# A change to a kernel

A Trainium2 kernel in raw Bass. Each change is traced through the code before it is run; then its result is given, and at the end why.

## The inputs

The reference program's inputs, by name, type and shape:

~~~text
L0_attn_hidden_states: float32 [8, 256, 256]
L0_attn_Wq: float32 [2048, 256]
L0_attn_Wk: float32 [512, 256]
L0_attn_Wv: float32 [512, 256]
L0_attn_Wo: float32 [256, 2048]
L0_attn_bo: float32 [256]
L0_ffn_Wg: float32 [8, 256, 256]
L0_ffn_Wu: float32 [8, 256, 256]
L0_ffn_Wd: float32 [8, 256, 256]
L0_ffn_Ga: float32 [2, 256, 64]
L0_ffn_Gb: float32 [2, 64, 256]
L0_ffn_Ua: float32 [2, 256, 64]
L0_ffn_Ub: float32 [2, 64, 256]
L0_ffn_Da: float32 [2, 256, 64]
L0_ffn_Db: float32 [2, 64, 256]
L0_ffn_Wr: float32 [256, 8]
L0_ffn_temperature: float32 [1]
L1_attn_Wq: float32 [256, 192]
L1_attn_Wk: float32 [256, 192]
L1_attn_Wv: float32 [256, 384]
L1_attn_Wa: float32 [256, 6]
L1_attn_Wb: float32 [256, 6]
L1_attn_Wg: float32 [256, 384]
L1_attn_Wo: float32 [384, 256]
L1_attn_conv_wq: float32 [192, 4]
L1_attn_conv_wk: float32 [192, 4]
L1_attn_conv_wv: float32 [384, 4]
L1_attn_A_log: float32 [6]
L1_attn_dt_bias: float32 [6]
L1_attn_norm_weight: float32 [64]
L1_ffn_gate_W: float32 [6, 256]
L1_ffn_W1: float32 [6, 256, 176]
L1_ffn_b1: float32 [6, 176]
L1_ffn_W2: float32 [6, 176, 256]
L1_ffn_b2: float32 [6, 256]
~~~

## The kernel

This version passes the check below. Parts that the changes do not touch are left out, as marked.

~~~python
import math
from contextlib import ExitStack
import concourse.bass as bass
from concourse import mybir
from concourse.alu_op_type import AluOpType as ALU
ACT = mybir.ActivationFunctionType
F32 = mybir.dt.float32
BF16 = mybir.dt.bfloat16
F32R = mybir.dt.float32r
I32 = mybir.dt.int32
AX_X = mybir.AxisListType.X
P = 128
BATCH, SEQ, HID = 8, 256, 256
# ... lines 14 to 24 left out
        def sb(name, shape, dt=F32):
            return ctx.enter_context(nc.sbuf_tensor(name, shape, dt))
# ... lines 27 to 69 left out
        def sb(name, shape, dt=F32):
            return ctx.enter_context(nc.sbuf_tensor("ln_" + name, shape, dt))
# ... lines 72 to 76 left out
        self.xnT = [first_xnT]
# ... lines 78 to 94 left out
    def root(self, act, S):
        nc = self.nc
        nc.scalar.preload_act_table_set("natural_log_exp_and_others")
        act.wait_ge(S["ln_var_ready"], 1)
        nc.scalar.activation(self.lnv[:], self.veps[:], ACT.Ln).then_inc(S["ln_root_ready"], 1)
        act.wait_ge(S["ln_root_ready"], 1)
        nc.scalar.activation(self.r0[:], self.lnv[:], ACT.Exp, scale=-0.5).then_inc(S["ln_root_ready"], 1)
# ... lines 102 to 135 left out
        def sb(name, shape, dt=F32):
            return ctx.enter_context(nc.sbuf_tensor("a_" + name, shape, dt))
        def sem(name):
            return ctx.enter_context(nc.semaphore("a_" + name))
        ps = ctx.enter_context(nc.psum_tensor("a_ps", [P, 8, 512], F32))
# ... lines 141 to 146 left out
        wo = next_weights.raw[:, 1].rearrange("p e c f -> p (e c f)").rearrange("p (h n) -> p h n", n=HID)
# ... lines 148 to 165 left out
        scores_ready, max_ready, exp_ready, probs_ready = [
            sem(s) for s in ("scores_ready", "max_ready", "exp_ready", "probs_ready")]
# ... lines 168 to 381 left out
                    def queries(h):
                        if h > BETWEEN:
                            pe.wait_ge(out_taken, min(GROUP_TILES, h - BETWEEN + 2))
                        project(KV_JOBS + h, h * HD)
                    def scores(h):
                        pe.wait_ge(proj_taken, KV_JOBS + h + 1)
                        for b in range(GROUP_BATCHES):
                            if h >= 1:
                                pe.wait_ge(exp_ready, 2 * (h - 1) + b + 1)
                            q, k = qT[:, h % 2, :], kT[:, h // REP, :]
                            diagonals = ps[:, SC[b], 0:4 * P].rearrange("p (s k) -> p s k", k=P)[:, 0:3:2, :]
                            nc.tensor.matmul(diagonals, r.ident_bf[:], r.causal_bf[:], start=True, stop=False,
                                             skip_group_check=True)
                            nc.tensor.matmul(ps[:, SC[b], 0:P], q[:, chunk(b, 0)], k[:, chunk(b, 0)],
                                             start=False, stop=True, skip_group_check=True)
                            nc.tensor.matmul(ps[:, SC[b], P:QW], q[:, chunk(b, 1)],
                                             k[:, 2 * b * P:(2 * b + 2) * P], start=False, stop=True,
                                             skip_group_check=True).then_inc(scores_ready, 1)
# ... lines 400 to 460 left out
NE, FE, RANK, NLORA = 8, 256, 64, 2
# ... lines 462 to 466 left out
class GateUpWeights:
    def __init__(self, nc, ctx, Wg, Wu):
        self.sources = (Wg, Wu)
        self.raw = ctx.enter_context(nc.sbuf_tensor("gate_up_raw", [P, 2, NE, DC, FE], F32))
# ... lines 471 to 474 left out
def experts(nc, r, ahead, gate_up_weights, Wd, Ga, Gb, Ua, Ub, Da, Db, Wr, temperature):
    with ExitStack() as ctx:
        def sb(name, shape, dt=F32):
            return ctx.enter_context(nc.sbuf_tensor("b_" + name, shape, dt))
        def sem(name):
            return ctx.enter_context(nc.semaphore("b_" + name))
        ps = ctx.enter_context(nc.psum_tensor("b_ps", [P, 8, 512], F32))
# ... lines 482 to 491 left out
        silu, product = [
            raw[:, 0].rearrange("p e c f -> p (e c f)")[:, k * FC * GROUP:(k + 1) * FC * GROUP].rearrange(
                "p (m t) -> p m t", t=GROUP) for k in range(2)]
        TE = [P, GROUP_TILES, NE]
        z, zone, ez, dist, zw, fb = [sb(s, TE) for s in ("z", "zone", "ez", "dist", "zw", "fb")]
        eq, key, first, second, rest, raw_w = [sb(s, TE) for s in ("eq", "key", "first", "second", "rest", "raw_w")]
# ... lines 498 to 584 left out
        wd = before_rounds.enter_context(nc.sbuf_tensor("b_wd", [P, NE, FC, HID], F32))
# ... lines 586 to 838 left out
DH, DK, DV = 6, 32, 64
KEYS, VALS = DH * DK, DH * DV
TAPS = 4
SUB = 16
BLOCKS = P // SUB
HALVES = SEQ // P
UNITS = DH * HALVES
# ... lines 846 to 854 stand in the diff
    NAMES = "ln_chained ln_var_ready ln_r0_ready ln_xn_ready ln_turned ln_copied ln_summed"
    def __init__(self, nc, ctx):
        def sb(name, shape):
            return ctx.enter_context(nc.sbuf_tensor("all_" + name, shape, F32))
# ... lines 859 to 866 left out
        self.xnT = sb("xnT", [P, DC, TOKENS])
# ... lines 868 to 902 left out
    def root(self, act, part, first, end):
        nc = self.nc
        act.wait_ge(self.var_ready, part + 1)
        nc.scalar.activation(self.lnv[:, first:end], self.veps[:, first:end], ACT.Ln).then_inc(self.r0_ready, 1)
        act.wait_ge(self.r0_ready, 2 * part + 1)
        nc.scalar.activation(self.r0[:, first:end], self.lnv[:, first:end], ACT.Exp, scale=-0.5
                             ).then_inc(self.r0_ready, 1)
# ... lines 910 to 935 left out
EARLY_TILES = 3 * GROUP_TILES
# ... lines 937 to 948 left out
def at(name, b, v):
    return b * PER_BATCH[name] + v
def delta(nc, r, n, w_q, w_k, w_v, w_a, w_b, w_g, w_o, conv_q, conv_k, conv_v, a_log, dt_bias, norm_weight):
    with ExitStack() as ctx:
        def sb(name, shape, dt=F32):
            return ctx.enter_context(nc.sbuf_tensor("c_" + name, shape, dt))
        def sem(name):
            return ctx.enter_context(nc.semaphore("c_" + name))
        ps = ctx.enter_context(nc.psum_tensor("c_ps", [P, 8, 512], F32))
        win = sb("win", [P, DC, 2 * KEYS + VALS])
        wgate = sb("wgate", [P, DC, VALS])
        wab = sb("wab", [P, DC, 2 * DH])
        wo = sb("wo", [P, VALS // P, HID])
        taps = sb("taps", [P, len(JOBS), TAPS])
# ... lines 963 to 968 stand in the diff
        head_ones = sb("head_ones", [P, P])
        own = sb("own", [P, DH, DV])
        ident2 = sb("ident2", [P, HALVES, P])
        urep = sb("urep", [P, SUB, UNITS, SUB])
        inv = sb("inv", [P, UNITS, SUB + 1])
        xnT = n.xnT
# ... lines 975 to 978 left out
        chan = sb("chan", [P, len(JOBS), SEQ])
        square = sb("square", [P, QK_JOBS, SEQ])
        a_all = sb("a_all", [P, DH, SEQ])
        kq = sb("kq", [P, 2, 2, SEQ])
        g_all = sb("g_all", [P, 2, P])
        gates_loaded, loaded, masks = [sem(x) for x in ("gates_loaded", "loaded", "masks")]
        S = {x: sem(x) for x in PER_BATCH}
        def load_weights(sp):
            def row(a, m):
                return a.rearrange("(a n) -> a n", a=1).to_broadcast([P, m])
            for dst, src in ((wab[:, :, 0:DH], w_a.rearrange("(c p) n -> p c n", p=P)),
# ... lines 990 to 1000 stand in the diff
                     (normw[0:DV, :], norm_weight.rearrange("(v a) -> v a", a=1)),
                     (normw[DV:P, :], norm_weight.rearrange("(v a) -> v a", a=1))]
            for dst, src in loads:
                sp.dma_start(dst, src).then_inc(loaded, 16)
            assert len(loads) == LOADS
# ... lines 1006 to 1016 stand in the diff
                                    pattern=[[-DK, P // DK], [0, DK]], channel_multiplier=1).then_inc(masks, 1)
            pool.wait_ge(masks, 2)
            nc.gpsimd.affine_select(out=blocks[:], in_=blocks[:], compare_op=ALU.is_ge, fill=0.0, base=SUB - 1,
                                    pattern=[[SUB, BLOCKS]], channel_multiplier=-1)
            nc.gpsimd.affine_select(out=head_ones[:], in_=head_ones[:], compare_op=ALU.is_ge, fill=0.0,
                                    base=DK - 1, pattern=[[DK, P // DK], [0, DK]],
                                    channel_multiplier=-1).then_inc(masks, 1)
# ... lines 1024 to 1030 stand in the diff
                 ).then_inc(signal, 16)
    for h in range(DH):
        rows = slice((h % 4) * DK, (h % 4 + 1) * DK)
        cols = slice(h * P, (h + 1) * P)
        sp.dma_start(g_all[rows, h // 4, :], g_dram[batch, cols].to_broadcast([DK, P])).then_inc(signal, 16)
SPREADS = 16 * (1 + DH)
class Channels:
    def __init__(self, nc, S, ps, banks, win, taps, chan, square, xnT):
        self.nc, self.S, self.ps, self.banks = nc, S, ps, banks
        self.win, self.taps, self.chan, self.square, self.xnT = win, taps, chan, square, xnT
# ... lines 1041 to 1045 left out
    def job(self, pe, b, j):
        nc, S = self.nc, self.S
        col, m = JOBS[j]
        if self.banks[j // 2] in self.banks[0:j // 2]:
            pe.wait_ge(S["conv_step"], at("conv_step", b, (TAPS - 1) * 2 * (self.banks.index(self.banks[j // 2]) + 1)))
        for c in range(DC):
            mm = nc.tensor.matmul(self.place(j), self.win[:, c, col:col + m], self.xnT[:, c, b * SEQ:(b + 1) * SEQ],
                                  start=(c == 0), stop=(c == DC - 1))
        mm.then_inc(S["job_ready"], 1)
    def tap(self, act, b, j):
        m = JOBS[j][1]
        act.wait_ge(self.S["job_ready"], at("job_ready", b, self.through(j)))
        self.nc.scalar.activation(self.chan[0:m, j, :], self.place(j), ACT.Copy,
                                  scale=self.taps[0:m, j, TAPS - 1:TAPS]).then_inc(self.S["tap_ready"], 1)
# ... lines 1060 to 1069 left out
    def silu(self, act, b, j):
        m = JOBS[j][1]
        act.wait_ge(self.S["conv_step"], at("conv_step", b, (TAPS - 1) * (j + 1)))
        self.nc.scalar.activation(self.chan[0:m, j, :], self.chan[0:m, j, :], ACT.Silu
                                  ).then_inc(self.S["silu_done"], 1)
    def squares(self, pool, b, j):
        m = JOBS[j][1]
# ... lines 1077 to 1083 stand in the diff
    blocks, even_neg, odd_neg, off_blocks, head_ones, own, ident2, urep, inv = consts
    with ExitStack() as ctx:
        def sb(name, shape, dt=F32):
            return ctx.enter_context(nc.sbuf_tensor("cd_" + name, shape, dt))
# ... lines 1088 to 1097 left out
        ab_ready, a_pre, exps_ready, a_in, a_ready, aT_ready, chained, scanned, stored, rate = [
# ... lines 1099 to 1105 stand in the diff
                load_weights(sp)
                sp.wait_ge(scanned, BATCH + 1)
                sp.dma_start(a_dram.rearrange("b (h t) -> h b t", h=DH),
                             aT[:].rearrange("h (b k) p -> h b (k p)", b=BATCH)).then_inc(stored, 16)
# ... lines 1110 to 1114 left out
            def _(act):
# ... lines 1116 to 1124 left out
                act.wait_ge(a_pre, 1)
# ... lines 1126 to 1139 stand in the diff
                make_masks(pool)
                pool.wait_ge(loaded, 16 * LOADS)
# ... lines 1142 to 1146 left out
            def _(pe):
                pe.wait_ge(gates_loaded, 16 * GATE_LOADS)
                for g in range(GROUPS):
# ... lines 1150 to 1157 left out
                    if g + 2 < GROUPS:
# ... lines 1159 to 1172 stand in the diff
                def link(ins):
# ... lines 1174 to 1227 left out
                dve.wait_ge(scanned, BATCH)
                nc.vector.memset(aT[:, :, 0:1], 0.0).then_inc(scanned, 1)
                for q in range(CONVS // 2, CONVS):
# ... lines 1231 to 1237 stand in the diff
            return ctx.enter_context(nc.sbuf_tensor("cb_" + name, shape, dt))
        WIDE = DV + DK
        SET = VALS + WIDE
        WIDES = (DH - 1) * WIDE
        rnorm = sb("rnorm", [P, QK_JOBS, SEQ])
# ... lines 1243 to 1250 left out
        aq = sb("aq", [P, 2, UNITS, 2, P])
# ... lines 1252 to 1260 left out
        ms = sb("ms", [P, HALVES, DH, 1])
        oT = r.first_xnT[:].rearrange("p c t -> p (c t)")[:, 0:HALVES * VALS].rearrange(
# ... lines 1263 to 1269 stand in the diff
        LAST = BATCH - 1
        channels = Channels(nc, S, ps, JOB_BANKS, win, taps, chan, square, xnT)
        def head_cols(h):
            return slice(h * DV, (h + 1) * DV)
        def half_cols(k):
            return slice(k * P, (k + 1) * P)
        def rights(s):
            if s:
# ... lines 1278 to 1292 stand in the diff
            eng.tensor_tensor(
# ... lines 1294 to 1298 left out
        def run(b, f, *args):
            if 0 <= b < BATCH:
                f(b, *args)
        def inside(b):
            return 0 <= b < BATCH
        with nc.Block() as block:
            @block.sync
            def _(sp):
                for c in range(1, BATCH):
                    m = c - 1
                    sp.wait_ge(S["e_ready"], at("e_ready", m, DH))
                    sp.wait_ge(S["kqg_ready"], at("kqg_ready", m, 2))
                    spread_decays(nc, sp, a_dram, g_dram, a_all, g_all, slice(c, c + 1), S["a_spread"])
# ... lines 1312 to 1320 stand in the diff
                    if m >= 2:
                        pool.wait_ge(S["o_ready"], at("o_ready", m - 2, 2))
                    for hs in range(2):
                        nc.gpsimd.tensor_tensor(kqg[:, m % 2, hs], kq[:, hs, :, P:SEQ],
                                                g_all[:, hs:hs + 1, :].to_broadcast([P, 2, P]), ALU.mult
                                                ).then_inc(S["kqg_ready"], 1)
# ... lines 1327 to 1338 left out
                def inverses(m):
                    pool.wait_ge(S["inv_step"], at("inv_step", m, 2 * (SUB - 1)))
                    if m >= 1:
                        pool.wait_ge(S["y_ready"], at("y_ready", m - 1, 2))
# ... lines 1343 to 1350 stand in the diff
            def _(dve):
                def scan(m, h):
# ... lines 1353 to 1361 left out
                def keys_by_token(m):
                    dve.wait_ge(S["klast_ready"], at("klast_ready", m, 1))
                    dve.wait_ge(S["kg_ready"], at("kg_ready", m, 2))
                    nc.vector.tensor_tensor(ktok[:, m % 2], ps[:, K_BANK, 0:KEYS].rearrange("p (h k) -> p h k", h=DH),
# ... lines 1366 to 1371 stand in the diff
                        nc.vector.scalar_tensor_tensor(aq[:, m % 2, h * HALVES + k], src,
                                                       beta[:, m * HALVES + k, h:h + 1],
                                                       E[:, h, k:k + 1, :].to_broadcast([P, 2, P]),
                                                       ALU.mult, ALU.mult).then_inc(S["aq_ready"], 1)
# ... lines 1376 to 1461 left out
                def convolve(c, first, to):
                    for q in range(first, to):
# ... lines 1464 to 1471 stand in the diff
                        n.normalise(dve, r.x, 0, n.RING)
                    if d == LAST:
# ... lines 1474 to 1494 stand in the diff
                    run(m, column_product, 1)
# ... lines 1496 to 1532 left out
                    run(m, column_sum, 10)
                    run(s, keep_state)
# ... lines 1535 to 1559 stand in the diff
                        n.sum_batches(dve, 2)
            @block.scalar
            def _(act):
                def gate_silu(m, k):
                    act.wait_ge(S["gates_ready"], at("gates_ready", m, k + 1))
                    if m >= 2:
                        act.wait_ge(S["gated"], at("gated", m - 2, 1))
# ... lines 1567 to 1582 stand in the diff
                def values_by_token(m, k):
                    act.wait_ge(S["vT_ready"], at("vT_ready", m, k + 1))
                    if k == 0:
                        nc.scalar.copy(right[:, m % 2, 0, 0:VALS], ps[:, V_BANKS[0], 0:VALS]
                                       ).then_inc(S["v_ready"], 1)
# ... lines 1588 to 1636 left out
                def root(d):
                    act.wait_ge(S["eps_added"], at("eps_added", d, 1))
                    nc.scalar.activation(ms[:], ms[:], ACT.Ln).then_inc(S["root_ready"], 1)
                    act.wait_ge(S["root_ready"], at("root_ready", d, 1))
                    nc.scalar.activation(ms[:], ms[:], ACT.Exp, scale=-0.5).then_inc(S["root_ready"], 1)
                def copy_oT(d, half):
# ... lines 1643 to 1656 stand in the diff
                            channels.tap(act, c, j)
                    for q in range(PAIRS + 1):
                        run(s, copy_n, q)
                    if d == LAST:
# ... lines 1661 to 1668 stand in the diff
                    for q in range(PAIRS + 1, 3 * PAIRS):
                        run(s, copy_n, q)
                    run(s, copy_y, 0)
                    for j in (2, 3):
# ... lines 1673 to 1727 stand in the diff
                        pe.wait_ge(S["n_copied"], at("n_copied", m - 1, 7))
                    rows = KEYS - P
# ... lines 1730 to 1742 left out
                def turn_low(m, p):
                    pe.wait_ge(S["aq_ready"], at("aq_ready", m, (10, 12, 12)[p]))
                    if p == 2:
                        pe.wait_ge(S["ktok_ready"], at("ktok_ready", m, 1))
                    for u in range(2 * HALVES):
                        mm = nc.tensor.transpose(ps[:, L_BANKS[p], u * P:(u + 1) * P],
                                                 aq[:, m % 2, p * 2 * HALVES + u, 0, :], r.ident[:])
                    mm.then_inc(S["lT_ready"], 1)
                def gates(m, k):
                    pe.wait_ge(S["l_ready"], at("l_ready", m, k + 2))
                    tokens = slice(m * SEQ + k * P, m * SEQ + (k + 1) * P)
                    for c in range(DC):
                        mm = nc.tensor.matmul(ps[:, GATE_BANKS[k], 0:VALS], xnT[:, c, tokens], wgate[:, c, :],
# ... lines 1756 to 1780 stand in the diff
                        pe.wait_ge(S["n_copied"], at("n_copied", b, PAIRS + p + 1))
                    for k in range(2 * HALVES):
# ... lines 1783 to 1786 left out
                                              start=True, stop=True)
# ... lines 1788 to 1801 stand in the diff
                        pe.wait_ge(S["y_copied"], at("y_copied", b, s + 1))
                        pe.wait_ge(S["n_copied"], at("n_copied", b, PAIRS))
# ... lines 1804 to 1827 left out
                def outputs(b, half):
                    if not half and b + 1 < BATCH:
                        pe.wait_ge(S["v_ready"], at("v_ready", b + 1, 1))
                    if half:
                        for hs, cols in HEAD_SETS:
                            nc.tensor.matmul(ps[:, O_BANKS[1], cols], kqg[:, b % 2, hs, 1, :], state[:, cols],
                                             start=(hs == 0), stop=False, skip_group_check=True)
# ... lines 1835 to 1846 stand in the diff
                                                 of[:, c * P:(c + 1) * P], r.ident[:])
                    mm.then_inc(S["oT_ready"], 1)
                def project_out(d, half):
                    pe.wait_ge(S["oT_copied"], at("oT_copied", d, half + 1))
                    if not half and d + 3 < BATCH:
                        pe.wait_ge(S["conv_step"], at("conv_step", d + 3, (TAPS - 1) * QK_JOBS))
                    elif not half:
                        pe.wait_ge(S["out_added"], at("out_added", d - 1, 2))
                    for c in range(VALS // P):
# ... lines 1856 to 1875 stand in the diff
# ... lines 1876 to 1878 left out
                    if d == LAST:
# ... lines 1880 to 1915 stand in the diff
# ... lines 1916 to 1923 left out
def routed(nc, r, n, packed, w_gate, out):
    with ExitStack() as ctx:
        def sb(name, shape, dt=F32):
            return ctx.enter_context(nc.sbuf_tensor("d_" + name, shape, dt))
        def sem(name):
            return ctx.enter_context(nc.semaphore("d_" + name))
        ps = ctx.enter_context(nc.psum_tensor("d_ps", [P, 8, 512], F32))
        HIDDEN, OUT = (0, 1, 2, 3), (4, 5)
        gate_w = sb("gate_w", [P, DC, EXPERTS])
        xnT, sums = n.xnT, n.sums
        BE = [1, BATCH, EXPERTS]
        rank_of, index_of = sb("rank_of", [1, 1, EXPERTS]), sb("index_of", [1, 1, EXPERTS])
        prob, eq, key, picked, rest, part = [sb(x, BE) for x in ("prob", "eq", "key", "picked", "rest", "part")]
# ... lines 1937 to 1947 left out
        S = {x: sem(x) for x in names}
# ... lines 1949 to 2154 left out
~~~

## The check

Each version is built for the chip and then run in the instruction-level simulator with its race detector on. The run must end, and the outputs must be finite and agree with the reference within bounds. A version can fail by a data race, a semaphore race, a deadlock, NaN or inf, wrong values, a read of memory that it has not written, or a refusal by the build. The simulator fills memory that was never written with NaN and refuses most reads of bytes that still belong to an earlier tile.

## Change 1, to the kernel above

~~~diff
--- before.py
+++ after.py
@@ -846,9 +846,8 @@
 SET0 = 4 * DV
 GATES = VALS + 2 * DH
 RMS_EPS = 1e-5
-JOBS = ((0, P), (KEYS, P), (P, KEYS - P), (KEYS + P, KEYS - P),
-        (2 * KEYS, P), (2 * KEYS + P, P), (2 * KEYS + 2 * P, P))
-QK_JOBS = 4
+JOBS = tuple((j * P, P) for j in range((2 * KEYS + VALS) // P))
+QK_JOBS = 2 * KEYS // P
 ATANH_TERMS = 8
 class NormAll:
     RING = 8
@@ -963,6 +962,7 @@
         dtb = sb("dtb", [P, 1, DH])
         neg_rate = sb("neg_rate", [P, 1, DH])
         normw = sb("normw", [P, 1])
+        qk_scale = sb("qk_scale", [P, 1])
         blocks = sb("blocks", [P, BLOCKS])
         even_neg, odd_neg = sb("even_neg", [P, 1]), sb("odd_neg", [P, 1])
         off_blocks = sb("off_blocks", [P, 1, P])
@@ -990,11 +990,13 @@
                              (wab[:, :, DH:], w_b.rearrange("(c p) n -> p c n", p=P)),
                              (dtb[:, 0, :], row(dt_bias, DH)), (neg_rate[:, 0, :], row(a_log, DH))):
                 sp.dma_start(dst, src).then_inc(gates_loaded, 16)
-            loads = [(win[:, :, 0:KEYS], w_q.rearrange("(c p) n -> p c n", p=P)),
-                     (win[:, :, KEYS:2 * KEYS], w_k.rearrange("(c p) n -> p c n", p=P)),
+            loads = [(win[:, :, 0:P], w_q[:, 0:P].rearrange("(c p) n -> p c n", p=P)),
+                     (win[:, :, P:2 * P], w_k[:, 0:P].rearrange("(c p) n -> p c n", p=P)),
+                     (win[:, :, 2 * P:P + KEYS], w_q[:, P:KEYS].rearrange("(c p) n -> p c n", p=P)),
+                     (win[:, :, P + KEYS:2 * KEYS], w_k[:, P:KEYS].rearrange("(c p) n -> p c n", p=P)),
                      (win[:, :, 2 * KEYS:], w_v.rearrange("(c p) n -> p c n", p=P)),
                      (taps[:, 0, :], conv_q[0:P, :]), (taps[:, 1, :], conv_k[0:P, :]),
-                     (taps[0:KEYS - P, 2, :], conv_q[P:KEYS, :]), (taps[0:KEYS - P, 3, :], conv_k[P:KEYS, :]),
+                     (taps[0:KEYS - P, 2, :], conv_q[P:KEYS, :]), (taps[KEYS - P:P, 2, :], conv_k[P:KEYS, :]),
                      (taps[:, QK_JOBS:, :], conv_v.rearrange("(j p) n -> p j n", p=P)),
                      (wgate[:], w_g.rearrange("(c p) n -> p c n", p=P)),
                      (wo[:], w_o.rearrange("(c p) n -> p c n", p=P)),
@@ -1006,11 +1008,14 @@
         def make_masks(pool):
             nc.gpsimd.memset(blocks[:], 1.0)
             nc.gpsimd.memset(head_ones[:], 1.0)
+            nc.gpsimd.memset(qk_scale[:], 1.0)
             nc.gpsimd.memset(kq[:], 0.0)
             nc.gpsimd.memset(g_all[:], 0.0)
             nc.gpsimd.memset(state[:], 0.0)
             nc.gpsimd.memset(inv[:, :, 0:1], 1.0).then_inc(masks, 1)
             pool.wait_ge(masks, 1)
+            nc.gpsimd.affine_select(out=qk_scale[:], in_=qk_scale[:], compare_op=ALU.is_ge, fill=float(DK),
+                                    base=P - KEYS, pattern=[[0, 1]], channel_multiplier=1)
             nc.gpsimd.affine_select(out=blocks[:], in_=blocks[:], compare_op=ALU.is_ge, fill=0.0, base=0,
                                     pattern=[[-SUB, BLOCKS]], channel_multiplier=1)
             nc.gpsimd.affine_select(out=head_ones[:], in_=head_ones[:], compare_op=ALU.is_ge, fill=0.0, base=0,
@@ -1024,7 +1029,7 @@
         decays(nc, r, n, ps, S, win, wo, normw, taps, chan, square, a_all, g_all, xnT, wab, dtb, neg_rate, beta, a_dram,
                g_dram, gates_loaded, loaded, masks, load_weights, make_masks,
                (blocks, even_neg, odd_neg, off_blocks, head_ones, own, ident2, urep, inv))
-        batches(nc, r, n, ps, S, win, wgate, wo, taps, blocks, even_neg, odd_neg, off_blocks, head_ones, own,
+        batches(nc, r, n, ps, S, win, wgate, wo, taps, qk_scale, blocks, even_neg, odd_neg, off_blocks, head_ones, own,
                 ident2, urep, inv, xnT, beta, a_dram, g_dram, state, chan, square, kq, a_all, g_all)
 def spread_decays(nc, sp, a_dram, g_dram, a_all, g_all, batch, signal):
     sp.dma_start(a_all[:].rearrange("p h t -> p (h t)"), a_dram[batch].to_broadcast([P, DH * SEQ])
@@ -1077,7 +1082,7 @@
         pool.wait_ge(self.S["silu_done"], at("silu_done", b, j + 1))
         self.nc.gpsimd.tensor_tensor(self.square[0:m, j, :], self.chan[0:m, j, :], self.chan[0:m, j, :], ALU.mult
                                      ).then_inc(self.S["square_ready"], 1)
-LOADS, GATE_LOADS = 12, 4
+LOADS, GATE_LOADS = 14, 4
 CONVS = len(JOBS) * (TAPS - 1)
 def decays(nc, r, n, ps, S, win, wo, normw, taps, chan, square, a_all, g_all, xnT, wab, dtb, neg_rate, beta_all, a_dram,
            g_dram, gates_loaded, loaded, masks, load_weights, make_masks, consts):
@@ -1099,7 +1104,7 @@
             sem(x) for x in ("ab_ready", "a_pre", "exps_ready", "a_in", "a_ready", "aT_ready", "chained", "scanned",
                              "stored", "rate")]
         AB, ROWS = 4, (0, 1, 2, 3)
-        first = Channels(nc, S, ps, (5, 6, 7, 5), win, taps, chan, square, xnT)
+        first = Channels(nc, S, ps, (5, 6, 7), win, taps, chan, square, xnT)
         with nc.Block() as block:
             @block.sync
             def _(sp):
@@ -1126,14 +1131,11 @@
                 nc.scalar.activation(u[:], u[:], ACT.Exp, scale=-1.0).then_inc(exps_ready, 1)
                 nc.scalar.activation(beta_all[:], ab[:, :, DH:], ACT.Exp, scale=-1.0).then_inc(exps_ready, 1)
                 act.wait_ge(loaded, 16 * LOADS)
-                for j in range(len(JOBS) - 1):
+                for j in range(len(JOBS)):
                     first.tap(act, 0, j)
                 act.wait_ge(a_in, 1)
                 nc.scalar.activation(decay[:], poly[:], ACT.Exp).then_inc(a_ready, 1)
-                first.silu(act, 0, 0)
-                first.silu(act, 0, 1)
-                first.tap(act, 0, len(JOBS) - 1)
-                for j in range(2, len(JOBS)):
+                for j in range(len(JOBS)):
                     first.silu(act, 0, j)
             @block.gpsimd
             def _(pool):
@@ -1159,14 +1161,13 @@
                         n.turn(pe, ps, r.ident, g + 2)
                 mm.then_inc(ab_ready, 1)
                 pe.wait_ge(loaded, 16 * LOADS)
-                for j in range(len(JOBS) - 1):
+                for j in range(len(JOBS)):
                     first.job(pe, 0, j)
                 pe.wait_ge(a_ready, 1)
                 for t in range(TILES):
                     col = (t % GROUP_TILES) * P
                     mm = nc.tensor.transpose(ps[0:DH, ROWS[t // GROUP_TILES], col:col + P], decay[:, t, :], r.ident[:])
                 mm.then_inc(aT_ready, 1)
-                first.job(pe, 0, len(JOBS) - 1)
             @block.vector
             def _(dve):
                 done = [0]
@@ -1231,7 +1232,7 @@
                     first.conv(dve, 0, q)
         end_of_round(nc, [gates_loaded, loaded, masks, ab_ready, a_pre, exps_ready, a_in, a_ready, aT_ready, chained, scanned,
                           stored, rate] + list(n.sems))
-def batches(nc, r, n, ps, S, win, wgate, wo, taps, blocks, even_neg, odd_neg, off_blocks, head_ones, own,
+def batches(nc, r, n, ps, S, win, wgate, wo, taps, qk_scale, blocks, even_neg, odd_neg, off_blocks, head_ones, own,
             ident2, urep, inv, xnT, beta, a_dram, g_dram, state, chan, square, kq, a_all, g_all):
     with ExitStack() as ctx:
         def sb(name, shape, dt=F32):
@@ -1263,7 +1264,7 @@
             "p (k c t) -> p k c t", k=HALVES, t=P)
         n.start = 0
         NORM_BANKS, N_BANKS, SCORE_BANKS, K_BANK, V_BANKS = (0, 1), (2, 3, 4), (0, 1), 2, (3, 4)
-        L_BANKS, SET_BANKS, O_BANKS, JOB_BANKS, GATE_BANKS = (0, 1, 2), (5, 6), (3, 5), (7, 7, 4, 0), (1, 2)
+        L_BANKS, SET_BANKS, O_BANKS, JOB_BANKS, GATE_BANKS = (0, 1, 2), (5, 6), (3, 5), (7, 7, 4), (2, 6)
         PAIRS = DH // 2
         TURNED_BANKS, DONE_BANK = (5, 6), 7
         STEPS = 4
@@ -1278,15 +1279,18 @@
                 return [(h, 1, slice(h * WIDE, (h + 1) * WIDE)) for h in range(DH - 1)]
             return [(h, 0, head_cols(h)) for h in range(DH)] + [(DH - 1, 1, slice(VALS, SET))]
         WIDTHS = (SET, WIDES)
+        HALF_ROWS = (slice(0, P // 2), slice(P // 2, P))
         HEAD_SETS = ((0, slice(0, SET0)), (1, slice(SET0, VALS)))
         def wides(t):
             return t[:, 0:WIDES].rearrange("p (h w) -> p h w", w=WIDE)
-        def normalise_channels(engine, eng, b, j, sem_name):
-            m = JOBS[j][1]
+        REST = KEYS - P
+        QUERIES, KEYS_AT = ((0, 0, P, 0, 1), (2, 0, REST, 1, 1)), ((1, 0, P, 0, 0), (2, REST, P, 1, 0))
+        def normalise_channels(engine, eng, b, part, sem_name):
+            j, first, end, hs, kind = part
             engine.wait_ge(S["rnorm_ready"], at("rnorm_ready", b, j + 1))
             if b >= 1:
                 engine.wait_ge(S["kT_ready"], at("kT_ready", b - 1, 1))
-            eng.tensor_tensor(kq[0:m, j // 2, 1 - j % 2, :], chan[0:m, j, :], rnorm[0:m, j, :],
+            eng.tensor_tensor(kq[0:end - first, hs, kind, :], chan[first:end, j, :], rnorm[first:end, j, :],
                               ALU.mult).then_inc(S[sem_name], 1)
         def spread_inverse(eng, p, sem_name):
             us = slice(p * 2 * HALVES, (p + 1) * 2 * HALVES)
@@ -1312,9 +1316,10 @@
                 sp.wait_ge(S["a_spread"], at("a_spread", BATCH, 0))
             @block.gpsimd
             def _(pool):
-                def kept_keys(m):
-                    for j in (0, 2):
-                        normalise_channels(pool, nc.gpsimd, m, j, "kq_pool")
+                def queries(m):
+                    for part in QUERIES:
+                        normalise_channels(pool, nc.gpsimd, m, part, "kq_pool")
+                def decayed_keys(m):
                     pool.wait_ge(S["kq_pool"], at("kq_pool", m, 2))
                     pool.wait_ge(S["kq_vector"], at("kq_vector", m, 2))
                     pool.wait_ge(S["a_spread"], at("a_spread", m + 1, 0))
@@ -1343,8 +1348,9 @@
                     for p in range(1, PAIRS):
                         spread_inverse(nc.gpsimd, p, "td_pool")
                 for t in range(BATCH + 2):
-                    run(t, kept_keys)
+                    run(t, queries)
                     run(t - 2, gated_outputs)
+                    run(t, decayed_keys)
                     run(t + 1, all_squares)
                     run(t, inverses)
             @block.vector
@@ -1366,6 +1372,7 @@
                                             klast[:].to_broadcast([P, DH, DK]), ALU.mult
                                             ).then_inc(S["ktok_ready"], 1)
                 def products(m, h):
+                    dve.wait_ge(S["e_ready"], at("e_ready", m, h + 1))
                     dve.wait_ge(S["scores_ready"], at("scores_ready", m, h + 1))
                     for k in range(HALVES):
                         src = ps[:, SCORE_BANKS[h % 2], k * 2 * P:(k + 1) * 2 * P].rearrange("p (c t) -> p c t", c=2)
@@ -1464,8 +1471,11 @@
                         channels.conv(dve, c, q)
                 for t in range(BATCH + 2):
                     c, m, s, d = t + 1, t, t - 1, t - 2
-                    for h in range(DH):
-                        run(m, scan, h)
+                    for part in KEYS_AT:
+                        if inside(m):
+                            normalise_channels(dve, nc.vector, m, part, "kq_vector")
+                    run(m, scan, 0)
+                    run(m, scan, 1)
                     if s == LAST:
                         n.statistics(dve, r.x, 0, 0, EARLY_TILES)
                         n.newton(dve, 0, 0, EARLY_TILES)
@@ -1474,21 +1484,21 @@
                         n.normalise(dve, r.x, n.RING, EARLY_TILES)
                         n.sum_batches(dve, 0)
                         n.sum_batches(dve, 1)
-                    run(m, last_decays)
-                    for j in (1, 3):
-                        if inside(m):
-                            normalise_channels(dve, nc.vector, m, j, "kq_vector")
                     run(m, products, 0)
                     run(c, convolve, 0, 1)
                     run(m, products, 1)
-                    run(c, convolve, 1, 3)
+                    run(c, convolve, 1, 2)
+                    run(m, scan, 2)
+                    run(m, scan, 3)
                     run(m, products, 2)
-                    run(c, convolve, 3, 4)
+                    run(c, convolve, 2, 4)
                     run(m, products, 3)
-                    run(c, convolve, 4, 5)
+                    run(m, scan, 4)
+                    run(m, scan, 5)
                     run(m, products, 4)
-                    run(c, convolve, 5, 6)
+                    run(c, convolve, 4, 6)
                     run(m, products, 5)
+                    run(m, last_decays)
                     run(m, fold_even)
                     run(m, fold_odd)
                     run(m, shuffles)
@@ -1535,25 +1545,23 @@
                     run(m, column_product, 11)
                     run(c, convolve, 13, 14)
                     run(m, column_sum, 11)
-                    run(c, convolve, 14, 15)
                     run(m, column_product, 12)
                     run(s, second_values)
                     run(m, column_sum, 12)
                     run(s, mean_square, 0)
                     run(m, column_product, 13)
+                    run(c, convolve, 14, 15)
+                    run(m, column_sum, 13)
                     run(c, convolve, 15, 16)
-                    run(m, column_sum, 13)
-                    run(c, convolve, 16, 17)
                     run(m, column_product, 14)
-                    run(c, convolve, 17, 18)
-                    run(m, column_sum, 14)
-                    run(c, convolve, 18, 19)
-                    run(m, column_product, 15)
                     run(d, add_out, 0)
                     run(d, add_out, 1)
+                    run(m, column_sum, 14)
+                    run(c, convolve, 16, 17)
+                    run(m, column_product, 15)
                     run(s, mean_square, 1)
                     run(m, column_sum, 15)
-                    run(c, convolve, 19, 21)
+                    run(c, convolve, 17, 18)
                     run(m, first_inverse)
                     run(s, add_epsilon)
                     if d == LAST:
@@ -1567,16 +1575,19 @@
                     nc.scalar.activation(gate[:, m % 2, k].rearrange("p h v -> p (h v)"),
                                          ps[:, GATE_BANKS[k], 0:VALS], ACT.Silu).then_inc(S["gate_taken"], 1)
                 def norm_ln(m, j):
-                    rows = JOBS[j][1]
-                    act.wait_ge(S["norms_ready"], at("norms_ready", m, 2 * (j // 2) + 2))
-                    nc.scalar.activation(rnorm[0:rows, j, :],
-                                         ps[0:rows, NORM_BANKS[j // 2], (j % 2) * SEQ:(j % 2 + 1) * SEQ],
-                                         ACT.Ln, scale=float(DK) if j % 2 == 0 else 1.0).then_inc(S["ln_ready"], 1)
+                    act.wait_ge(S["norms_ready"], at("norms_ready", m, min(2 * (j // 2) + 2, QK_JOBS)))
+                    nc.scalar.activation(rnorm[:, j, :],
+                                         ps[:, NORM_BANKS[j // 2], (j % 2) * SEQ:(j % 2 + 1) * SEQ],
+                                         ACT.Ln, scale=(float(DK), 1.0, qk_scale[:])[j]).then_inc(S["ln_ready"], 1)
                 def norm_exp(m, j):
-                    rows = JOBS[j][1]
                     act.wait_ge(S["ln_ready"], at("ln_ready", m, j + 1))
-                    nc.scalar.activation(rnorm[0:rows, j, :], rnorm[0:rows, j, :], ACT.Exp, scale=-0.5
+                    nc.scalar.activation(rnorm[:, j, :], rnorm[:, j, :], ACT.Exp, scale=-0.5
                                          ).then_inc(S["rnorm_ready"], 1)
+                def norm_roots(m):
+                    for j in range(QK_JOBS):
+                        norm_ln(m, j)
+                    for j in range(QK_JOBS):
+                        norm_exp(m, j)
                 def channels_free(c):
                     act.wait_ge(S["kq_pool"], at("kq_pool", c - 1, 2))
                     act.wait_ge(S["kq_vector"], at("kq_vector", c - 1, 2))
@@ -1643,14 +1654,10 @@
                     act.wait_ge(S["oT_ready"], at("oT_ready", d, half + 1))
                     nc.scalar.copy(oT[:, half].rearrange("p c t -> p (c t)"), ps[:, TURNED_BANKS[half], 0:VALS]
                                    ).then_inc(S["oT_copied"], 1)
+                nc.scalar.preload_act_table_set("natural_log_exp_and_others")
+                norm_roots(0)
                 for t in range(BATCH + 2):
                     c, m, s, d = t + 1, t, t - 1, t - 2
-                    nc.scalar.preload_act_table_set("natural_log_exp_and_others")
-                    run(d, root)
-                    for j in range(QK_JOBS):
-                        run(m, norm_ln, j)
-                    for j in range(QK_JOBS):
-                        run(m, norm_exp, j)
                     run(c, channels_free)
                     for j in (0, 1):
                         if inside(c):
@@ -1661,8 +1668,6 @@
                         n.copy(act, ps, 0)
                     run(d, copy_oT, 0)
                     run(d, copy_oT, 1)
-                    if s == LAST:
-                        n.root(act, 0, 0, EARLY_TILES)
                     if d == LAST:
                         n.copy(act, ps, 1)
                         n.copy(act, ps, 2)
@@ -1673,55 +1678,59 @@
                         if inside(c):
                             channels.tap(act, c, j)
                     run(s, copy_y, 1)
+                    if inside(c):
+                        channels.silu(act, c, 0)
+                        channels.silu(act, c, 1)
                     run(m, second_keys)
                     run(m, values_by_token, 0)
                     run(m, values_by_token, 1)
                     if inside(c):
-                        channels.silu(act, c, 0)
-                        channels.silu(act, c, 1)
+                        channels.silu(act, c, 2)
                         channels.tap(act, c, 4)
                         channels.tap(act, c, 5)
                     run(s, solved_keys)
                     run(s, copy_wkT)
                     run(s, squares, 0)
                     run(s, save_output, 0)
-                    if inside(c):
-                        channels.tap(act, c, 6)
-                        channels.silu(act, c, 2)
-                        channels.silu(act, c, 3)
+                    if inside(c) or inside(s):
+                        nc.scalar.preload_act_table_set("natural_log_exp_and_others")
+                    run(c, norm_roots)
                     run(s, squares, 1)
                     run(s, save_output, 1)
+                    run(s, root)
+                    if s == LAST:
+                        n.root(act, 0, 0, EARLY_TILES)
+                    run(m, gate_silu, 0)
+                    run(m, gate_silu, 1)
                     if inside(c):
-                        channels.silu(act, c, 4)
-                    run(m, gate_silu, 0)
-                    if inside(c):
-                        channels.silu(act, c, 5)
-                        channels.silu(act, c, 6)
-                    run(m, gate_silu, 1)
+                        for j in range(QK_JOBS, len(JOBS)):
+                            channels.silu(act, c, j)
             @block.tensor
             def _(pe):
                 def norms(m, j):
-                    rows = JOBS[j][1]
                     pe.wait_ge(S["square_ready"], at("square_ready", m, j + 1))
-                    if j == 0:
-                        pe.wait_ge(S["conv_step"], at("conv_step", m, CONVS))
-                    if j == 2 and m >= 1:
-                        pe.wait_ge(S["gate_taken"], at("gate_taken", m - 1, 1))
-                    nc.tensor.matmul(ps[0:rows, NORM_BANKS[j // 2], (j % 2) * SEQ:(j % 2 + 1) * SEQ],
-                                     head_ones[0:rows, 0:rows], square[0:rows, j, :], start=True, stop=True
+                    if m >= 1:
+                        pe.wait_ge(S["l_ready"], at("l_ready", m - 1, j // 2 + 1))
+                    nc.tensor.matmul(ps[:, NORM_BANKS[j // 2], (j % 2) * SEQ:(j % 2 + 1) * SEQ],
+                                     head_ones[:], square[:, j, :], start=True, stop=True
                                      ).then_inc(S["norms_ready"], 1)
-                def scores(m, h):
-                    rows = slice((h % 4) * DK, (h % 4 + 1) * DK)
-                    if h == 0:
+                def all_norms(m):
+                    for j in range(QK_JOBS):
+                        norms(m, j)
+                def scores(m, first):
+                    if first == 0:
                         pe.wait_ge(S["kq_pool"], at("kq_pool", m, 2))
                         pe.wait_ge(S["kq_vector"], at("kq_vector", m, 2))
-                    if h >= 2:
-                        pe.wait_ge(S["aq_ready"], at("aq_ready", m, HALVES * (h - 1)))
+                    else:
+                        pe.wait_ge(S["aq_ready"], at("aq_ready", m, HALVES * first))
                     for k in range(HALVES):
-                        mm = nc.tensor.matmul(ps[:, SCORE_BANKS[h % 2], k * 2 * P:(k + 1) * 2 * P],
-                                              kq[rows, h // 4, 0, half_cols(k)], kq[rows, h // 4, :, half_cols(k)],
-                                              start=True, stop=True)
-                    mm.then_inc(S["scores_ready"], 1)
+                        for h in (first, first + 1):
+                            rows = slice((h % 4) * DK, (h % 4 + 1) * DK)
+                            mm = nc.tensor.matmul(ps[:, SCORE_BANKS[h % 2], k * 2 * P:(k + 1) * 2 * P],
+                                                  kq[rows, h // 4, 0, half_cols(k)],
+                                                  kq[rows, h // 4, :, half_cols(k)], start=True, stop=True)
+                            if k == HALVES - 1:
+                                mm.then_inc(S["scores_ready"], 1)
                 def turn_keys(m):
                     pe.wait_ge(S["kqg_ready"], at("kqg_ready", m, 2))
                     if m >= 1:
@@ -1756,25 +1765,24 @@
                                               start=(c == 0), stop=(c == DC - 1))
                     mm.then_inc(S["gates_ready"], 1)
                 def job(c, j):
-                    m = c - 1
+                    if j == 0:
+                        pe.wait_ge(S["conv_step"], at("conv_step", c - 1, (TAPS - 1) * 4))
                     if j == 0 and c >= 4:
                         pe.wait_ge(S["out_added"], at("out_added", c - 4, 2))
                     if j == 4:
-                        pe.wait_ge(S["v_ready"], at("v_ready", m, 3))
-                    if j == 6:
-                        pe.wait_ge(S["l_ready"], at("l_ready", m, 1))
+                        pe.wait_ge(S["v_ready"], at("v_ready", c - 1, 3))
                     channels.job(pe, c, j)
                 def n_product(b, q):
                     kind, p = divmod(q, PAIRS)
                     if q == 0:
                         pe.wait_ge(S["td_vector"], at("td_vector", b, 1))
-                        pe.wait_ge(S["gate_taken"], at("gate_taken", b, 2))
+                        pe.wait_ge(S["gate_taken"], at("gate_taken", b, 1))
                     elif kind == 0:
                         pe.wait_ge(S["td_pool"], at("td_pool", b, p))
                     if q == 1 and b >= 1:
                         pe.wait_ge(S["saved"], at("saved", b - 1, 1))
                     if q == 2 and b + 1 < BATCH:
-                        pe.wait_ge(S["conv_step"], at("conv_step", b + 1, (TAPS - 1) * 6))
+                        pe.wait_ge(S["conv_step"], at("conv_step", b + 1, CONVS))
                     if kind:
                         pe.wait_ge(S["n_copied"], at("n_copied", b, q - 2))
                     if kind == 2:
@@ -1788,14 +1796,16 @@
                     mm.then_inc(S["n_ready"], 1)
                 def multiply(s, mat, src, signal):
                     for h, half, cols in rights(s):
-                        mm = nc.tensor.matmul(ps[:, SET_BANKS[s], cols], mat[:, h * HALVES + half, :],
-                                              src[:, cols], start=True, stop=True)
+                        for rows in HALF_ROWS:
+                            mm = nc.tensor.matmul(ps[rows, SET_BANKS[s], cols], mat[:, h * HALVES + half, rows],
+                                                  src[:, cols], start=True, stop=True)
                     mm.then_inc(S[signal], 1)
                 def solve_blocks(b, s):
                     if b >= 1:
                         pe.wait_ge(S["oT_copied"], at("oT_copied", b - 1, s + 1))
                     pe.wait_ge(S["v_ready"], at("v_ready", b, 3))
                     pe.wait_ge(S["kg_ready"], at("kg_ready", b, 2))
+                    pe.wait_ge(S["gate_taken"], at("gate_taken", b, 2))
                     multiply(s, tdT, right[:, b % 2, s], "y_ready")
                 def step(b, k, s):
                     if k == 0:
@@ -1835,12 +1845,15 @@
                         pe.wait_ge(S["x1_ready"], at("x1_ready", b, 1))
                     for h in range(DH):
                         src = x1[:, head_cols(h)] if half else y[:, 0, head_cols(h)]
-                        mm = nc.tensor.matmul(ps[:, O_BANKS[half], head_cols(h)],
-                                              aq[:, b % 2, h * HALVES + half, 1, :], src, start=not half, stop=True,
-                                              skip_group_check=bool(half))
+                        for rows in HALF_ROWS:
+                            mm = nc.tensor.matmul(ps[rows, O_BANKS[half], head_cols(h)],
+                                                  aq[:, b % 2, h * HALVES + half, 1, rows], src, start=not half,
+                                                  stop=True, skip_group_check=bool(half))
                     mm.then_inc(S["o_ready"], 1)
                 def turn_out(d, half):
                     pe.wait_ge(S["o_done"], at("o_done", d, 1))
+                    if half and d + 1 < BATCH:
+                        pe.wait_ge(S["gate_taken"], at("gate_taken", d + 1, 2))
                     of = o[:, half].rearrange("p h v -> p (h v)")
                     for c in range(VALS // P):
                         mm = nc.tensor.transpose(ps[:, TURNED_BANKS[half], c * P:(c + 1) * P],
@@ -1856,20 +1869,17 @@
                         mm = nc.tensor.matmul(ps[:, DONE_BANK, half * HID:(half + 1) * HID], oT[:, half, c, :], wo[:, c, :],
                                               start=(c == 0), stop=(c == VALS // P - 1))
                     mm.then_inc(S["out_ready"], 1)
+                all_norms(0)
                 for t in range(BATCH + 2):
                     c, m, s, d = t + 1, t, t - 1, t - 2
-                    for j in range(QK_JOBS):
-                        run(m, norms, j)
                     run(c, job, 0)
                     run(c, job, 1)
+                    run(m, scores, 0)
                     run(s, n_product, 0)
-                    run(m, scores, 0)
                     run(s, n_product, 1)
-                    run(m, scores, 1)
                     run(s, n_product, 2)
                     run(m, scores, 2)
                     run(s, n_product, 3)
-                    run(m, scores, 3)
                     if d == LAST:
                         pe.wait_ge(S["saved"], at("saved", LAST, 2))
                         n.turn(pe, ps, r.ident, 0)
@@ -1880,36 +1890,34 @@
                         n.turn(pe, ps, r.ident, 2)
                     run(s, n_product, 4)
                     run(m, scores, 4)
-                    run(s, n_product, 5)
-                    run(m, scores, 5)
-                    for q in range(2 * PAIRS, 3 * PAIRS):
+                    for q in range(PAIRS + 2, 3 * PAIRS):
                         run(s, n_product, q)
                     run(s, solve_blocks, 0)
+                    run(s, solve_blocks, 1)
                     run(c, job, 2)
                     run(c, job, 3)
-                    run(s, solve_blocks, 1)
                     run(m, turn_keys)
                     run(s, step, 0, 0)
+                    run(s, step, 0, 1)
                     run(m, turn_values, 0)
-                    run(s, step, 0, 1)
                     run(m, turn_values, 1)
                     run(s, step, 1, 0)
+                    run(s, step, 1, 1)
                     run(m, turn_low, 0)
-                    run(s, step, 1, 1)
                     run(m, turn_low, 1)
                     run(s, step, 2, 0)
+                    run(s, step, 2, 1)
                     run(m, turn_low, 2)
-                    run(s, step, 2, 1)
                     run(c, job, 4)
                     run(s, step, 3, 0)
+                    run(s, step, 3, 1)
                     run(c, job, 5)
-                    run(s, step, 3, 1)
                     run(s, new_state)
                     run(d, project_out, 0)
                     run(s, turn_solved_keys)
                     run(s, outputs, 0)
+                    run(c, all_norms)
                     run(s, known)
-                    run(c, job, 6)
                     run(d, project_out, 1)
                     run(s, outputs, 1)
                     run(m, gates, 0)
~~~

### Trace

1. Hunks in order.
- JOBS becomes six (j*128, 128) entries and QK_JOBS becomes 3.
- `qk_scale` [P,1] is added.
- The loads repack `win` and `taps`.
- `make_masks` fills `qk_scale`, which is passed to `batches`.
- LOADS becomes 14; `first` uses banks (5,6,7); the seventh job is dropped.
- JOB_BANKS becomes (7,7,4), GATE_BANKS becomes (2,6); HALF_ROWS, QUERIES and KEYS_AT are added.
- Pool: `kept_keys` splits into `queries` and `decayed_keys`.
- Vector: key normalisation moves first, scans interleave with products, and convolve steps are renumbered to 18.
- Scalar: `norm_roots`, `root(s)`, `n.root` and the silus move.
- Tensor: norms move to the previous iteration, scores go in pairs, and the waits on `l_ready`, `gate_taken` and `conv_step` change.

2. Is the packing right? KEYS=192 and VALS=384, so there are 768/128 = 6 jobs. `win` columns are 0:128 q, 128:256 k, 256:320 q rest, 320:384 k rest, then v. `taps` row 2 holds q in partitions 0:64 and k in 64:128. The old 12 loads become 14, which agrees with LOADS.

3. Is `qk_scale` correct? The affine value is p-64, so partitions 0..63 take fill 32 and 64..127 keep 1.0: q rest, then k rest. The memset precedes the `inv` memset that raises `masks`, and the select stands behind `pool.wait_ge(masks, 1)`. It is read only in `batches`, after the block of `decays`. A [P,1] fp32 scale is a legal pointer operand.

4. Is the part operand legal? `(2, REST, P, 1, 0)` gives inputs `chan[64:128]` and `rnorm[64:128]` and output `kq[0:64,1,0]`. Both SBUF inputs start at partition 64, the same quadrant, which the Trainium skill's VectorE page asks for. The old indices (j//2, 1-j%2) give the same four destinations.

5. Norms and scores. `norms(m,j)` waits `l_ready` at m-1 for 1,1,2, freeing banks 0 and 1. `norm_ln` waits min(2*(j//2)+2, 3) = 2,2,3. Scores 0 wait for both kq counts at 2, which need `rnorm_ready` 3, so the norm banks have been read. Scores 2 and 4 wait `aq_ready` 4 and 8, freeing both score banks.

6. Gates. `gates(m,0)` waits `l_ready` 2 but now writes bank 2, which is `L_BANKS[2]`. Does the third reader end in time? For m=0..6, `all_norms(c)` comes first and needs `square_ready` 3, so silu 2, so `conv_step` 9. Vector issues that step in the omitted stretch, behind `fold_even`, `fold_odd` and `shuffles`. For m=7 the norms are skipped, but the `x1_ready` wait of `outputs(6,1)` still stands ahead of the gates. The reader of L_BANKS is unprinted, so this stays probable rather than closed. Bank 6 is guarded against later writes by the new `gate_taken` waits in `solve_blocks` and `turn_out`.

7. Bank 7. `project_out` still waits `(TAPS - 1) * QK_JOBS`, now 9 where it was 12. Job 3 also sits in bank 7, and its convolve steps are 9..11. Half 0 may therefore write bank 7 while Vector still reads job 3 there. What could order it is `new_state`, ahead of it on the tensor queue, whose waits are left out. A bank conflict is possible here, not proven.

8. Ordinary trips on Scalar, t=0 and t=4. `silu(c,0)` and `silu(c,1)` wait `conv_step` 3 and 6, the second of which is issued after products 4. Scores 4 need `aq_ready` 8 and, at t=4, `n_copied` values made before. `norm_roots(c)` waits on norms, whose squares follow silu 2, earlier on the same queue. `root(s)` waits `eps_added(s)`, which Vector raises at the end of the same iteration. Up to there Vector needs taps 0..5, squares and copies, all ahead of `root(s)`. These trips run.

9. Last trips: t=8, so s=7=LAST, m=8, d=6. Vector runs `if s == LAST:` near the head of the iteration:
 `n.statistics(dve, r.x, 0, 0, EARLY_TILES)`
 `n.newton(dve, 0, 0, EARLY_TILES)`
 and then `n.normalise(dve, r.x, 0, n.RING)`.
Everything for s=7, down to `run(s, add_epsilon)`, stands behind these on Vector's in-order queue.

10. Where does the root estimate for that part come from? `n.root(act, 0, 0, EARLY_TILES)` writes `self.r0[:, first:end]` on Scalar, raising `r0_ready` after waiting `var_ready`. The old place was right after `copy_oT(d, 1)`, needing only statistics and early work. The new place is after `run(s, save_output, 1)` and `run(s, root)`.

11. Following Scalar at t=8: `root(7)` runs `act.wait_ge(S["eps_added"], at("eps_added", d, 1))` with d=7. Its increment comes from Vector's `add_epsilon(7)`, at the end of t=8. Scalar cannot reach `n.root` before that.

12. Can Vector pass `newton` and `normalise` without `r0`? Their bodies (in lines 868 to 902) are left out. A Newton refinement of an inverse root starts from the estimate, and only `root` is shown writing `r0`. The normalisation needs the refined root too. A correct wait on `r0_ready` therefore stands in one of them, and both precede `add_epsilon(7)`.

13. The cycle: Vector at `newton` waits `r0_ready`; Scalar's `n.root` is behind `root(7)`; `root(7)` waits `eps_added`; that is behind `newton` on Vector. `squares(7,1)`, also ahead of `n.root`, needs `outputs(7,1)` and `x1_ready`, apparently raised by Vector's `second_values` further down, a second way round. Batches 0 to 5 are unaffected because `if s == LAST` is false through t=7.

14. Remaining places. `multiply` and `outputs` with HALF_ROWS write partitions 0:64 and 64:128. In half 1 the `start` matmul of `kqg` covers all partitions first, so accumulation stands. `products` waits `e_ready` h+1, with scans 2,3 and 4,5 issued before they are needed.

15. Weighing. The wait cycle at t=8 is met on every schedule, provided the unprinted `newton` or `normalise` waits for `r0`, which its data demands. The bank 7 wait of 9 would be a conflict at c=3..7, in earlier iterations, but only if nothing unseen orders it; it ranks second as possible. The bank 2 gate write ranks third. The forecast is a deadlock in iteration 8 between Vector and Scalar.

Verdict before the run: it deadlocks (chance of passing: 14 in 100).

### Result

The version failed with a data race.

~~~text
RaceCondition: Single-core race (core 0)
WRITE(c_chan) without proper synchronization with prior op READ(c_chan) which is PE instruction #4140, but this WRITE is only synchronized with PE instructions through #4135.
Prior Instruction I-10266 :  PE Matmult wait:S[c_silu_done]>=6 out=[dt.float32@c_ps_set+1536:[[4096, 128], [1, 128]]] in=[dt.float32@ident_set:[[128, 128], [1, 128]], dt.float32@c_chan_set+768:[[1536, 128], [1, 128]]] start_tensor_calc=True stop_tensor_calc=True is_transpose=True tile_size=(128, 128) tile_position=(0, 0) 
Current Instruction I-9473 : ACT Activation wait:S[c_job_ready]>=10 out=[dt.float32@c_chan_set+768:[[1536, 128], [1, 256]]] in=[dt.float32@c_ps_set+3840:[[4096, 128], [1, 256]], 0, dt.float32@c_taps_set+15:[[24, 128], [1, 1]], 0] func=ActivationFunctionType.Copy  update:S[c_tap_ready]++1
~~~

## Trying a fix

The WRITE is `channels.tap(act, 1, 3)`: `c_job_ready` >= 10 is 6 + 4, and offset 768 is `chan[:, 3]`. The READ, PE #4140, waits `c_silu_done` >= 6 and transposes that row into bank 3: likely `turn_values(0, 0)`. PE is known done only through #4135. Shrinking QK_JOBS to 3 made job 3 a value job, whose old row `channels_free` does not cover, yet its tap kept its place. It needs both `vT_ready` counts of the batch before; waiting after `copy_y` 1 avoids relying on `second_keys`. The same renumbering left job 3 out of `project_out`'s wait (9, needs 12), and `gates` 0 now writes `L_BANKS[2]` on `l_ready` 2, needing 3. Steps 9 to 13's likely cycle is cut too: `n.root` stood behind `root(7)`.

~~~diff
--- before.py
+++ after.py
@@ -1669,4 +1669,7 @@
                     run(d, copy_oT, 0)
                     run(d, copy_oT, 1)
+                    if s == LAST:
+                        nc.scalar.preload_act_table_set("natural_log_exp_and_others")
+                        n.root(act, 0, 0, EARLY_TILES)
                     if d == LAST:
                         n.copy(act, ps, 1)
@@ -1675,11 +1678,12 @@
                         run(s, copy_n, q)
                     run(s, copy_y, 0)
-                    for j in (2, 3):
-                        if inside(c):
-                            channels.tap(act, c, j)
+                    if inside(c):
+                        channels.tap(act, c, 2)
                     run(s, copy_y, 1)
                     if inside(c):
                         channels.silu(act, c, 0)
                         channels.silu(act, c, 1)
+                        act.wait_ge(S["vT_ready"], at("vT_ready", m, 2))
+                        channels.tap(act, c, 3)
                     run(m, second_keys)
                     run(m, values_by_token, 0)
@@ -1699,6 +1703,4 @@
                     run(s, save_output, 1)
                     run(s, root)
-                    if s == LAST:
-                        n.root(act, 0, 0, EARLY_TILES)
                     run(m, gate_silu, 0)
                     run(m, gate_silu, 1)
@@ -1759,5 +1761,5 @@
                     mm.then_inc(S["lT_ready"], 1)
                 def gates(m, k):
-                    pe.wait_ge(S["l_ready"], at("l_ready", m, k + 2))
+                    pe.wait_ge(S["l_ready"], at("l_ready", m, 3))
                     tokens = slice(m * SEQ + k * P, m * SEQ + (k + 1) * P)
                     for c in range(DC):
@@ -1863,5 +1865,5 @@
                     pe.wait_ge(S["oT_copied"], at("oT_copied", d, half + 1))
                     if not half and d + 3 < BATCH:
-                        pe.wait_ge(S["conv_step"], at("conv_step", d + 3, (TAPS - 1) * QK_JOBS))
+                        pe.wait_ge(S["conv_step"], at("conv_step", d + 3, (TAPS - 1) * 4))
                     elif not half:
                         pe.wait_ge(S["out_added"], at("out_added", d - 1, 2))
~~~

Tap 3 now follows both value transposes, and its count and order among the taps stay. Those transposes stand behind `step` 0, which needs `copy_y` 1, already ahead on Scalar, so the wait should end. The wait of 12 and the early `n.root` restore what the passing kernel had. Left-out waits in the Vector stretch, or other limits tied to QK_JOBS, may still hide a race or deadlock, so success is likely but open. Chance of passing: 66 in 100.

The patched version passed the check.

The pass confirms that tap 3 behind both `vT_ready` counts closes the reported race; the patched version was not run on a chip. That is a cure: on Scalar's queue it moves tap 3 from before `copy_y` 1 to after silus 0 and 1. No run tested the waits of 12 and of `l_ready` 3, or the move of `n.root`, alone. The reasons that rest on `second_keys` and on `newton` guess at left-out lines.

## Why change 1 failed

A wait on the producer of new data does not order a write after the readers of the old data, unless the producer itself comes after those readers. `job_ready` says that job 3's product is in its bank and that the PE instructions before it are done, but the transposes stand behind job 3 on the tensor queue. The printed waits of `channels_free`, on `kq_pool` and `kq_vector`, cover the readers of jobs 0 to 2.

At t=0 a chip could be harmed, depending on timing. The Trainium skill's architecture page says the engines run in parallel and synchronise only through semaphores, and none orders this pair. From t=1 to t=6 the printed order is the wrong one: tap 3 stands before `copy_y` 1 on Scalar, and `step` 0, ahead of the value transposes on the tensor queue, waits for `y_copied`. If `copy_y`, whose body is left out, raises that count, the transposes always come after the tap has overwritten the row.

In the starting kernel job 3 fed `kq`, so `channels_free` covered it, and the value taps 4 to 6 came after `values_by_token`, whose `vT_ready` waits follow the transposes.

The trace in hindsight. Step 8 is where it went wrong. It walked Scalar at t=0, counted "taps 0..5, squares and copies" and closed with "These trips run", checking only that waits could be met, never who still reads `chan` when a tap rewrites it. Step 2 had noted that the columns after q and k rest are "then v", yet index 3 was not carried to the literal `(2, 3)` in the tap loop. Comparing that with `QK_JOBS` of 3 and with job 3 ahead of `turn_values` on the tensor queue shows the race in the first iteration.

Step 15 ranked the t=8 cycle of steps 9 to 13 first. The race at t=0 precedes it, so the failing run never reached that cycle, whose link through `newton` was inferred. The patched version takes `n.root` out from behind `root(7)`, so its pass neither confirms nor refutes the cycle.

The bank 7 and bank 2 suspicions of steps 7 and 6 are not settled either: the patched version strengthens both waits, and no run shows whether the weaker ones would have failed.

To carry over. When a job table is renumbered, recheck every literal index kept from the old numbering: for each buffer slice it rewrites, name the readers of the old data in its new role and the wait or explicit drain that puts the write after them.
